# Attention phase: PSUM bank assignment of the output-transpose, max-transpose and output-projection stages, and the order of stages within a trip

A Trainium2 kernel in raw Bass, reviewed for correctness before it was run.

## The reference

~~~python
import numpy as np
import jax
import jax.numpy as jnp
def _softmax(x, axis=-1):
    return jax.nn.softmax(x, axis=axis)
def _gelu(x):
    return jax.nn.gelu(x, approximate=True)
def _silu(x):
    return jax.nn.silu(x)
def _sigmoid(x):
    return jax.nn.sigmoid(x)
def _layernorm(x, axis=-1, eps=1e-05):
    m = jnp.mean(x, axis=axis, keepdims=True)
    v = jnp.var(x, axis=axis, keepdims=True)
    return (x - m) / jnp.sqrt(v + eps)
def _scatter_add(tgt, idx, src, axis=0):
    return tgt.at[idx].add(src)
def _segment_sum(src, seg, n):
    return jax.ops.segment_sum(src, seg, n)
kernel_name = 'mk_xattn_ffn_d1_seqx_r4_2ed512'
def setup_inputs(seed: int=0):
    np.random.seed(seed)
    _w = jnp.asarray
    def _rec_inputs():
        import jax
        import jax.numpy as jnp
        _rk = jax.random.key(seed)
        x = 7.22e-05 + 1 * jax.random.normal(jax.random.fold_in(_rk, 1), (128, 128, 256), jnp.float32)
        _lenS = 128 - jax.random.randint(jax.random.fold_in(_rk, 7), (128,), 0, max(1, 128 // 4) + 1, jnp.int32)
        _lenS2 = 128 - jax.random.randint(jax.random.fold_in(_rk, 8), (128,), 0, max(1, 128 // 4) + 1, jnp.int32)
        _ctx_1024P = jax.random.normal(jax.random.fold_in(_rk, 11), (128, 16, 256), jnp.float32)
        _ctx_1024c = jax.random.dirichlet(jax.random.fold_in(_rk, 511), 0.3 * jnp.ones((16,), jnp.float32), (128, 128))
        _ctx_1024t = jnp.einsum('bsk,bkd->bsd', _ctx_1024c, _ctx_1024P)
        _ctx_1024t = _ctx_1024t * jax.lax.rsqrt(jnp.mean(jnp.square(_ctx_1024t)) + 1e-12) * 0.953939
        ctx_1024 = 4.13588e-05 + 0.999923 * (_ctx_1024t + 0.3 * jax.random.normal(jax.random.fold_in(_rk, 611), (128, 128, 256), jnp.float32))
        return (x, ctx_1024)
    x, ctx_1024 = _rec_inputs()
    def _L0_xattn_setup():
        import jax, jax.numpy as jnp
        import numpy as np
        EMB_DIM = 256
        NUM_HEADS = 16
        HEAD_DIM = EMB_DIM // NUM_HEADS
        key = jax.random.key(seed)
        ks = jax.random.split(key, 7)
        B, S, E = (4, 512, EMB_DIM)
        scale = 1.0 / np.sqrt(E)
        return {'q': jax.random.normal(ks[0], (B, S, E), dtype=jnp.float32), 'k': jax.random.normal(ks[1], (B, S, E), dtype=jnp.float32), 'v': jax.random.normal(ks[2], (B, S, E), dtype=jnp.float32), 'Wq': jax.random.normal(ks[3], (E, E), dtype=jnp.float32) * scale, 'Wk': jax.random.normal(ks[4], (E, E), dtype=jnp.float32) * scale, 'Wv': jax.random.normal(ks[5], (E, E), dtype=jnp.float32) * scale, 'Wo': jax.random.normal(ks[6], (E, E), dtype=jnp.float32) * scale}
    _L0_xattn_all = _L0_xattn_setup()
    _L0_xattn_in = {k: v for k, v in _L0_xattn_all.items() if k in ('Wq', 'Wk', 'Wv', 'Wo')}
    del _L0_xattn_all
    def _L0_ffn_setup():
        import jax, jax.numpy as jnp
        import numpy as np
        H_DIM, E_DIM = (256, 128)
        N_SHARED, N_ROUTED, TOP_K = (2, 16, 4)
        B, S = (4, 512)
        key = jax.random.key(seed)
        ks = jax.random.split(key, 6)
        sc = 1.0 / np.sqrt(H_DIM)
        ec = 1.0 / np.sqrt(E_DIM)
        return {'x': jax.random.normal(ks[0], (B, S, H_DIM), dtype=jnp.float32), 'shared_up': jax.random.uniform(ks[1], (N_SHARED, E_DIM, H_DIM), jnp.float32, -sc, sc), 'shared_down': jax.random.uniform(ks[2], (N_SHARED, H_DIM, E_DIM), jnp.float32, -ec, ec), 'routed_up': jax.random.uniform(ks[3], (N_ROUTED, E_DIM, H_DIM), jnp.float32, -sc, sc), 'routed_down': jax.random.uniform(ks[4], (N_ROUTED, H_DIM, E_DIM), jnp.float32, -ec, ec), 'router_w': jax.random.uniform(ks[5], (N_ROUTED, H_DIM), jnp.float32, -sc, sc)}
    _L0_ffn_all = _L0_ffn_setup()
    _L0_ffn_in = {k: v for k, v in _L0_ffn_all.items() if k in ('shared_up', 'shared_down', 'routed_up', 'routed_down', 'router_w')}
    del _L0_ffn_all
    return {'x': x, 'ctx_1024': ctx_1024, 'L0_xattn_Wq': _L0_xattn_in['Wq'], 'L0_xattn_Wk': _L0_xattn_in['Wk'], 'L0_xattn_Wv': _L0_xattn_in['Wv'], 'L0_xattn_Wo': _L0_xattn_in['Wo'], 'L0_ffn_shared_up': _L0_ffn_in['shared_up'], 'L0_ffn_shared_down': _L0_ffn_in['shared_down'], 'L0_ffn_routed_up': _L0_ffn_in['routed_up'], 'L0_ffn_routed_down': _L0_ffn_in['routed_down'], 'L0_ffn_router_w': _L0_ffn_in['router_w']}
def reference(x, ctx_1024, L0_xattn_Wq, L0_xattn_Wk, L0_xattn_Wv, L0_xattn_Wo, L0_ffn_shared_up, L0_ffn_shared_down, L0_ffn_routed_up, L0_ffn_routed_down, L0_ffn_router_w):
    import jax
    import jax.numpy as jnp
    def _L0_xattn_ref(q, k, v, Wq, Wk, Wv, Wo):
        import jax, jax.numpy as jnp
        import numpy as np
        EMB_DIM = 256
        NUM_HEADS = 16
        HEAD_DIM = EMB_DIM // NUM_HEADS
        B, S, E = q.shape
        H, D = (NUM_HEADS, HEAD_DIM)
        qh = (q @ Wq.T).reshape(B, S, H, D).transpose(0, 2, 1, 3)
        kh = (k @ Wk.T).reshape(B, S, H, D).transpose(0, 2, 1, 3)
        vh = (v @ Wv.T).reshape(B, S, H, D).transpose(0, 2, 1, 3)
        scores = jnp.einsum('bhse,bhte->bhst', qh, kh) / jnp.sqrt(jnp.float32(D))
        attn = jax.nn.softmax(scores, axis=-1)
        out = jnp.einsum('bhst,bhtd->bshd', attn, vh).reshape(B, S, E)
        return out @ Wo.T
    def _L0_ffn_ref(x, shared_up, shared_down, routed_up, routed_down, router_w):
        import jax, jax.numpy as jnp
        import numpy as np
        H_DIM, E_DIM = (256, 128)
        N_SHARED, N_ROUTED, TOP_K = (2, 16, 4)
        B, S = (4, 512)
        b, s, h = x.shape
        xt = x.reshape(-1, h)
        up_s = jnp.einsum('th,seh->tse', xt, shared_up)
        shared = jnp.einsum('tse,she->th', jax.nn.gelu(up_s, approximate=False), shared_down)
        probs = jax.nn.softmax(xt @ router_w.T, axis=-1)
        topk_p, topk_i = jax.lax.top_k(probs, TOP_K)
        gate = jnp.zeros_like(probs).at[jnp.arange(xt.shape[0])[:, None], topk_i].add(topk_p)
        up_r = jnp.einsum('th,reh->tre', xt, routed_up)
        act = jax.nn.gelu(up_r, approximate=False) * gate[:, :, None]
        routed = jnp.einsum('tre,rhe->th', act, routed_down)
        return (shared + routed).reshape(b, s, h)
    x = x + _L0_xattn_ref(_layernorm(x, axis=-1), ctx_1024, ctx_1024, L0_xattn_Wq, L0_xattn_Wk, L0_xattn_Wv, L0_xattn_Wo)
    x = x + _L0_ffn_ref(_layernorm(x, axis=-1), L0_ffn_shared_up, L0_ffn_shared_down, L0_ffn_routed_up, L0_ffn_routed_down, L0_ffn_router_w)
    return x
_drawn_inputs = setup_inputs
def setup_inputs(seed=0):
    import zlib
    import numpy as np
    out = dict(_drawn_inputs(seed))
    spreads = {}
    factors = {}
    for name, (base, spread) in spreads.items():
        noise = np.random.default_rng([zlib.crc32(name.encode()), seed]).standard_normal(out[name].shape)
        drawn = base * np.exp(spread * noise) if base else spread * noise
        out[name] = jnp.asarray(drawn.astype(out[name].dtype))
    for name, factor in factors.items():
        out[name] = (out[name] * factor).astype(out[name].dtype)
    return out
~~~

## The kernel before

This version passed the check below.

Parts that the change does not touch are left out, as marked.

~~~python
import concourse.bass as bass
from concourse import mybir
from contextlib import ExitStack
F32 = mybir.dt.float32
F32R = mybir.dt.float32r
BF16 = mybir.dt.bfloat16
I32 = mybir.dt.int32
ALU = mybir.AluOpType
ACT = mybir.ActivationFunctionType
AX = mybir.AxisListType
P = 128
B, S, E = 128, 128, 256
KC = E // P
NH, HD = 16, 16
GT = 4
G = B // GT
T = GT * P
NSH, NRT, TOPK, EH = 2, 16, 4, 128
NX = NSH + NRT
HW = 2 * HD
SCALE = 1.0 / HD ** 0.5
EPS = 1e-5
RT = 512
NT = (B * S * TOPK + NRT * (RT - 1)) // RT
SETS = -(-NT // 4)
SET = 4 * RT
NU = NT + G
W = E + 2 * NRT
AHEAD = 6
ATT_BANKS = {"S": [0, 1, 2, 3], "K0": [4], "K1": [6], "Q0": [4], "Q1": [6], "VA": [4], "VB": [6], "PV": [5], "OTR": [7],
             "MT": [5], "OT": [7], "XT": [1, 2], "XT2": [1, 2], "RL": [1], "RK": [1], "OP": [0], "ST": [4, 5, 6, 7]}
FFN_BANKS = {"TR": lambda u: [0, 1], "U": lambda r: [2 + r % 2], "DN": lambda u: [4 + 2 * (u % 2), 5 + 2 * (u % 2)]}
def attention_steps():
    out = [("LN1", 0), ("NA1", 0), ("XT", 0), ("K0", 0), ("K1", 0), ("Q0", 0), ("Q1", 0), ("VA", 0), ("VB", 0), ("VA", 1), ("VB", 1),
           ("LN1", 1), ("NA1", 1), ("XT", 1), ("S", 0), ("MT", 0), ("ST", 0)]
    for n in range(B):
        g, i = divmod(n, GT)
        first, second, third, after = {
            0: (("K0", g + 1), ("K1", g + 1), ("RK", g - 2), [("R2", g - 2)]),
            1: (("Q0", g + 1), ("Q1", g + 1), ("XT2", g - 1), [("LN1", g + 2)]),
            2: (("VA", 2 * g + 2), ("VB", 2 * g + 2), ("RL", g - 1), []),
            3: (("VA", 2 * g + 3), ("VB", 2 * g + 3), ("XT", g + 2), [("LN2", g), ("R1", g - 1), ("WS", g)])}[i]
        s = TOPK * (n - 2 * GT - 1)
        out += [("S", n + 1), ("SC", s), first, ("PV", n), ("SC", s + 1)]
        if i == 2:
            out.append(("NA1", g + 2))
        out += [second, ("OTR", n)]
        if i == 0:
            out.append(("NA2", g - 1))
        out += [("SC", s + 2), third, ("OT", n), ("SC", s + 3), ("MT", n + 1), ("OP", n), ("ST", n + 1)]
        out += after
    g = G
    out += [("RK", g - 2), ("R2", g - 2), ("NA2", g - 1), ("XT2", g - 1), ("RL", g - 1), ("R1", g - 1), ("RK", g - 1), ("R2", g - 1)]
    out += [("SC", k) for k in range(TOPK * (B - 2 * GT - 1), TOPK * B)]
    last = {"SC": TOPK * B, "S": B, "MT": B, "ST": B, "VA": 2 * G, "VB": 2 * G}
    return [(name, n) for name, n in out if 0 <= n < last.get(name, B if name in ("PV", "OTR", "OT", "OP") else G)]
def ffn_units():
    out = [("S", g) for g in range(AHEAD)]
    rest = G - AHEAD
    g = AHEAD
    for t in range(NT):
        out.append(("R", t))
        while g < G and (g - AHEAD + 1) * NT <= (t + 1) * (rest + 1):
            out.append(("S", g))
            g += 1
    return out
UNITS = ffn_units()
UPS = [(u, k) for u, (kind, _) in enumerate(UNITS) for k in range(1 if kind == "R" else NSH)]
BLOCK = {n: u for u, (kind, n) in enumerate(UNITS) if kind == "R"}
def ffn_steps():
    out, up = [], 0
# ... lines 72 to 86 left out
ATT = attention_steps()
FFN = ffn_steps()
def ordinals():
    count, seen = [0] * 8, {}
    for steps, banks in ((ATT, lambda name, n: ATT_BANKS.get(name, [])),
                         (FFN, lambda name, n: FFN_BANKS[name](n) if name in FFN_BANKS else [])):
        for name, n in steps:
# ... lines 94 to 97 left out
NTH = ordinals()
def program(nc, x, ctx_t, wq, wk, wv, wo, wall_in, rw, out):
    es = ExitStack()
    with es:
        def sem(name):
            return es.enter_context(nc.semaphore(name))
        def sb(name, shape, dt=F32):
            return es.enter_context(nc.sbuf_tensor(name, shape, dt))
        xs = nc.dram_tensor("xs", (SETS * SET, W), F32).ap()
        yt = nc.dram_tensor("yt", (B * S * TOPK + SET, E), F32).ap()
        x2d = nc.dram_tensor("x2d", (B * S, E), F32).ap()
        yd = nc.dram_tensor("yd", (B * S, E), F32).ap()
        td = nc.dram_tensor("td", (P, 2), I32).ap()
# ... lines 111 to 139 left out
        wall = routed.enter_context(nc.sbuf_tensor("wall", [P, NRT, 2, 2, E], F32R))
        early = ExitStack()
        def sa(name, shape, dt=F32):
            return early.enter_context(nc.sbuf_tensor(name, shape, dt))
# ... lines 144 to 170 left out
        def sc(name, shape, dt=F32):
            return late.enter_context(nc.sbuf_tensor(name, shape, dt))
# ... lines 173 to 186 left out
        gb = [es.enter_context(nc.sbuf_tensor(f"gb{k}", [P, GT, TOPK, E], F32)) for k in range(4)]
        rr = [es.enter_context(nc.sbuf_tensor(f"rr{k}", [P, GT, E], F32)) for k in range(4)]
        banks = [es.enter_context(nc.psum_tensor(f"A{b}", [P, 512], F32)) for b in range(8)]
# ... lines 190 to 215 left out
        def wait_filled(eng, b, stg, n):
            eng.wait_ge(fill[b], NTH[b, stg, n])
        def wait_drained(eng, b, stg, n):
            eng.wait_ge(drain[b], NTH[b, stg, n])
        def wait_free(eng, b, stg, n):
            wait(eng, drain[b], NTH[b, stg, n] - 1)
        def run(steps, parts):
            for name, n in steps:
# ... lines 224 to 230 left out
        def _(sp):
# ... lines 232 to 237 left out
            def LN1(g):
# ... lines 239 to 241 left out
                load_x(g)
            def VB(n):
                g, k = divmod(n, 2)
                if k == 1 and g + 2 < G:
                    wait_filled(sp, 6, "VB", n)
                    load_ctx(g + 2)
            def LN2(g):
                sp.wait_ge(y_ready, GT * (g + 1))
                sp.dma_start(token_rows(yd, g), xb[g % 4][:, :, :]).then_inc(y_kept[g % 4], 16)
                sp.wait_ge(xn2_ready, GT * (g + 1))
                sp.dma_start(token_rows(x2d, g), x2[g % 4][:, :, 0:E]).then_inc(x2_kept[g % 4], 16)
# ... lines 253 to 262 left out
            def load_weights(r):
                sp.dma_start(stage[r % 2][:, :, :, :], wall_in[:, NSH + r:NSH + r + 1, :, :]).then_inc(stage_in[r % 2], 16)
            load_x(0)
            load_ctx(0)
            for dst, src in ((wks, wk), (wqs, wq), (wvs, wv), (wos, wo)):
                sp.dma_start(dst[:, :, :], src.rearrange("(c p) n -> p c n", p=P)).then_inc(w_in, 16)
            sp.dma_start(wr[:, :, :], rw.rearrange("(c p) r -> p c r", p=P)).then_inc(w_in, 16)
            sp.dma_start(wsh[:, :, :, :], wall_in[:, 0:NSH, :, :]).then_inc(w_in, 16)
# ... lines 271 to 298 left out
            sp.wait_ge(table_out, 16)
            sp.dma_start(flat[0:1, :], td.rearrange("(o p) k -> o (p k)", o=1)).then_inc(table_in, 16)
            def DN(u):
                kind, n = UNITS[u]
# ... lines 303 to 341 left out
        def _(pe):
            mm, tr = nc.tensor.matmul, nc.tensor.transpose
            def project(b, w, c, src, cols=slice(0, T)):
                for k in range(KC):
                    ins = mm(banks[b][:, :], w[:, k, c * P:(c + 1) * P], src[:, k, cols], start=k == 0, stop=k == KC - 1)
                ins.then_inc(fill[b], 1)
            def K0(g):
                pe.wait_ge(ctx_in[g % 2], 16 * (g // 2 + 1))
                wait_free(pe, 4, "K0", g)
                project(4, wks, 0, cg[g % 2])
            def K1(g):
                wait_free(pe, 6, "K1", g)
                project(6, wks, 1, cg[g % 2])
            def Q0(g):
                wait_drained(pe, 1, "XT", g)
                wait_drained(pe, 2, "XT", g)
                wait_free(pe, 4, "Q0", g)
                project(4, wqs, 0, xt)
            def Q1(g):
                wait_free(pe, 6, "Q1", g)
                project(6, wqs, 1, xt)
            def values(n, half, b, stg):
# ... lines 364 to 366 left out
                for c in range(KC):
                    ins = mm(banks[b][:, 0:E], cg[g % 2][:, c, i * P:(i + 1) * P], wvs[:, c, :], start=c == 0, stop=c == KC - 1)
                ins.then_inc(fill[b], 1)
            def VA(n):
                values(n, 0, 4, "VA")
            def VB(n):
                values(n, 1, 6, "VB")
            def XT(g):
                wait_free(pe, 1, "XT", g)
                wait_free(pe, 2, "XT", g)
                for i in range(GT):
                    pe.wait_ge(xn_ready, g * GT + i + 1)
                    for c in range(KC):
                        ins = tr(banks[1 + c][:, i * P:(i + 1) * P], xn[:, i, c * P:(c + 1) * P], ident[:, :])
                        if i == GT - 1:
                            ins.then_inc(fill[1 + c], 1)
            def Sc(n):
                g, i = divmod(n, GT)
                if i == 0:
                    wait_drained(pe, 4, "K0", g)
                    wait_drained(pe, 6, "K1", g)
                    wait_drained(pe, 4, "Q0", g)
                    wait_drained(pe, 6, "Q1", g)
                for b in range(4):
                    wait_free(pe, b, "S", n)
                for c in range(KC):
                    for b in range(4):
                        rows = slice(32 * b, 32 * b + 32)
                        ins = mm(banks[b][:, c * 2 * P:(c + 1) * 2 * P], qt[g % 2][rows, c, i * P:(i + 1) * P],
                                 km[g % 2][rows, c, i, :, :].rearrange("p e n -> p (e n)"), start=True, stop=True)
                        if c == KC - 1:
                            ins.then_inc(fill[b], 1)
            def MT(n):
                pe.wait_ge(m_lo, n + 1)
                wait_free(pe, 5, "MT", n)
                tr(banks[5][:, 0:P], ms[n % 2][:, :, :].rearrange("p b k -> p (b k)"), ident[:, :])\
                    .then_inc(fill[5], 1)
            def ST(n):
                g, i = divmod(n, GT)
                wait_drained(pe, 5, "MT", n)
                for b in range(4):
                    wait_free(pe, 4 + b, "ST", n)
                for r in range(4):
                    c, e = divmod(r, 2)
                    for b in range(4):
                        rows = slice(32 * b, 32 * b + 32)
                        mm(banks[4 + b][:, r * P:(r + 1) * P], km[g % 2][rows, c, i, e, :], qt[g % 2][rows, c, i * P:(i + 1) * P],
                           start=True, stop=False)
                    for b in range(4):
                        rows = slice(32 * b, 32 * b + 32)
                        ins = mm(banks[4 + b][:, r * P:(r + 1) * P], sel[rows, r, :], mt[n % 2][rows, :], start=False, stop=True)
                        if r == 3:
                            ins.then_inc(fill[4 + b], 1)
            def PV(n):
                g, i = divmod(n, GT)
                stg = "VA" if i % 2 == 0 else "VB"
                wait_drained(pe, 4 if i % 2 == 0 else 6, stg, 2 * g + i // 2)
                wait_free(pe, 5, "PV", n)
                for b in range(4):
                    wait_drained(pe, 4 + b, "ST", n)
                    for q in range(4):
                        h = 4 * b + q
                        ins = mm(banks[5][32 * q:32 * q + 32, b * P:(b + 1) * P], vp[g % 2][:, i, h, :], pr[:, h, :],
                                 start=True, stop=True)
                ins.then_inc(fill[5], 1)
            def OTR(n):
                wait_drained(pe, 5, "PV", n)
                wait_free(pe, 7, "OTR", n)
                for b in range(4):
                    ins = tr(banks[7][:, b * P:(b + 1) * P], osb[:, b, :], ident[:, :])
                ins.then_inc(fill[7], 1)
            def OT(n):
                wait_drained(pe, 7, "OTR", n)
                flat = o[:, :, :].rearrange("p h d -> p (h d)")
                for c in range(KC):
                    ins = tr(banks[7][:, c * P:(c + 1) * P], flat[:, c * P:(c + 1) * P], ident[:, :])
                ins.then_inc(fill[7], 1)
            def OP(n):
                wait_drained(pe, 7, "OT", n)
                wait_free(pe, 0, "OP", n)
                for c in range(KC):
                    ins = mm(banks[0][:, 0:E], ot[:, c, :], wos[:, c, :], start=c == 0, stop=c == KC - 1)
                ins.then_inc(fill[0], 1)
            def XT2(g):
                wait_free(pe, 1, "XT2", g)
                wait_free(pe, 2, "XT2", g)
                for i in range(GT):
                    pe.wait_ge(xn2_ready, g * GT + i + 1)
                    for c in range(KC):
                        ins = tr(banks[1 + c][:, i * P:(i + 1) * P], x2[g % 4][:, i, c * P:(c + 1) * P], ident[:, :])
                        if i == GT - 1:
                            ins.then_inc(fill[1 + c], 1)
            def RL(g):
                wait_drained(pe, 1, "XT2", g)
                wait_drained(pe, 2, "XT2", g)
                wait_free(pe, 1, "RL", g)
                for i in range(GT):
                    for c in range(KC):
                        ins = mm(banks[1][:, i * NRT:(i + 1) * NRT], t32[:, c, i * P:(i + 1) * P], wr[:, c, :],
                                 start=c == 0, stop=c == KC - 1)
                ins.then_inc(fill[1], 1)
            def RK(g):
                pe.wait_ge(r_mask, g + 1)
                wait_free(pe, 1, "RK", g)
                m = gm[g % 2]
                mm(banks[1][:, 0:(GT + 1) * NRT], lowb[:, :], m[:, :, :].rearrange("p i r -> p (i r)"), start=True, stop=False)
                for i in range(GT):
                    ins = mm(banks[1][:, (i + 1) * NRT:(GT + 1) * NRT], oneb[:, :],
                             m[:, i:i + 1, :].broadcast_to([P, GT - i, NRT]), start=False, stop=i == GT - 1)
                ins.then_inc(fill[1], 1)
            pe.wait_ge(const_pool, 3)
            pe.wait_ge(const_set, 1)
            pe.wait_ge(w_in, 96)
            run(ATT, {"K0": K0, "K1": K1, "Q0": Q0, "Q1": Q1, "VA": VA, "VB": VB, "XT": XT, "S": Sc, "MT": MT, "ST": ST,
                      "PV": PV, "OTR": OTR, "OT": OT, "OP": OP, "XT2": XT2, "RL": RL, "RK": RK})
            def TR(u):
                pe.wait_ge(xr_in[u % 3], 16 * (u // 3 + 1))
                for c in range(KC):
                    wait_free(pe, c, "TR", u)
                for c in range(KC):
                    for q in range(GT):
                        ins = tr(banks[c][:, q * P:(q + 1) * P], xr[u % 3][:, q, c * P:(c + 1) * P], ident[:, :])
                    ins.then_inc(fill[c], 1)
            def U(r):
                u, part = UPS[r]
# ... lines 492 to 504 left out
                for k, (wgt, m) in enumerate(passes):
                    ins = mm(banks[b][:, :], wgt, m, start=k == 0, stop=k == len(passes) - 1)
                ins.then_inc(fill[b], 1)
            def DN(u):
                kind, n = UNITS[u]
# ... lines 510 to 518 left out
                for q in range(GT):
# ... lines 520 to 526 left out
                    for k, (h, w) in enumerate(passes):
                        ins = mm(dst, h, w, start=k == 0, stop=k == len(passes) - 1)
                    if q % 2 == 1:
                        ins.then_inc(fill[own[q // 2]], 1)
            run(FFN, {"TR": TR, "U": U, "DN": DN})
        @block.scalar
        def _(act_e):
            ac = nc.scalar.activation
            def keys(g, c, b, stg):
                wait_filled(act_e, b, stg, g)
                src = banks[b][:, :].rearrange("p (i t) -> p i t", i=GT)
                for e in range(2):
                    ins = ac(km[g % 2][:, c, :, e, :], src, ACT.Copy, scale=mask[:, e:e + 1])
                ins.then_inc(drain[b], 1)
            def K0(g):
                keys(g, 0, 4, "K0")
            def K1(g):
                keys(g, 1, 6, "K1")
            def Q0(g):
                wait_filled(act_e, 4, "Q0", g)
                ac(qt[g % 2][:, 0, :], banks[4][:, :], ACT.Copy).then_inc(drain[4], 1)
            def Q1(g):
                wait_filled(act_e, 6, "Q1", g)
                ac(qt[g % 2][:, 1, :], banks[6][:, :], ACT.Copy).then_inc(drain[6], 1)
            def XT(g):
                for c in range(KC):
                    wait_filled(act_e, 1 + c, "XT", g)
                    ac(xt[:, c, :], banks[1 + c][:, :], ACT.Copy).then_inc(drain[1 + c], 1)
            def XT2(g):
                for c in range(KC):
                    wait_filled(act_e, 1 + c, "XT2", g)
                    ac(t32[:, c, :], banks[1 + c][:, :], ACT.Copy).then_inc(drain[1 + c], 1)
            def ST(n):
                for b in range(4):
                    wait_filled(act_e, 4 + b, "ST", n)
                    ac(pr[:, 4 * b:4 * b + 4, :].rearrange("p h s -> p (h s)"), banks[4 + b][:, :], ACT.Exp, scale=SCALE)\
                        .then_inc(drain[4 + b], 1)
            def PV(n):
                wait_filled(act_e, 5, "PV", n)
                ac(osb[:, :, :].rearrange("p b s -> p (b s)"), banks[5][:, :], ACT.Copy).then_inc(drain[5], 1)
            def OT(n):
                wait_filled(act_e, 7, "OT", n)
                ac(ot[:, :, :].rearrange("p c s -> p (c s)"), banks[7][:, 0:E], ACT.Copy).then_inc(drain[7], 1)
            def R1(g):
                wait_drained(act_e, 1, "RL", g)
                wait(act_e, r1, 6 * g)
                ac(ex[:, :, :], ls[:, :, :], ACT.Exp).then_inc(r_exp, 1)
            def NA1(g):
                act_e.wait_ge(ln1_rs, g + 1)
                if g > 0:
                    wait_filled(act_e, 1, "XT", g - 1)
                    wait_filled(act_e, 2, "XT", g - 1)
                for i in range(GT):
                    ac(xn[:, i, :], xb[g % 4][:, i, :], ACT.Identity, bias=nb1[:, i:i + 1], scale=rs1[:, i:i + 1])\
                        .then_inc(xn_ready, 1)
            def NA2(g):
                act_e.wait_ge(ln2_rs, g + 1)
                wait(act_e, sent[g % 4], 16 * TOPK * GT * (g // 4))
                wait(act_e, x2_kept[g % 4], 16 * (g // 4))
                for i in range(GT):
                    ac(x2[g % 4][:, i, 0:E], xb[g % 4][:, i, :], ACT.Identity, bias=nb2[:, i:i + 1], scale=rs2[:, i:i + 1])\
                        .then_inc(xn2_ready, 1)
            act_e.wait_ge(const_set, 1)
            run(ATT, {"NA1": NA1, "NA2": NA2, "K0": K0, "K1": K1, "Q0": Q0, "Q1": Q1, "XT": XT, "XT2": XT2, "ST": ST, "PV": PV, "OT": OT, "R1": R1})
            def WC(t):
                if t == 0:
                    act_e.wait_ge(table_in, 16)
                if t >= 3:
                    wait_filled(act_e, FFN_BANKS["DN"](BLOCK[t - 3])[1], "DN", BLOCK[t - 3])
                k = 2 * (t % P) + t // P
                e = act_e.value_load(flat[0:1, k:k + 1], min_val=0, max_val=NRT - 1)
                ac(wt[t % 3][:, :, :, :].rearrange("p a b e -> p (a b e)"),
                   wall[:, bass.ds(e, 1), :, :, :].rearrange("p n a b e -> p (n a b e)"), ACT.Copy).then_inc(wc, 1)
            def TR(u):
                kind, n = UNITS[u]
                for c in range(KC):
                    wait_filled(act_e, c, "TR", u)
                    if kind == "R":
                        ac(xh[n % 2][:, c, :], banks[c][:, :], ACT.Copy).then_inc(x_hi, 1)
                    else:
                        ac(xf[n % 2][:, c, :], banks[c][:, :], ACT.Copy).then_inc(drain[c], 1)
            def U(r):
                u, part = UPS[r]
                kind, n = UNITS[u]
                b = banks[2 + r % 2]
                wait_filled(act_e, 2 + r % 2, "U", r)
                if kind == "R":
                    ac(b[:, :], b[:, :], ACT.Gelu).then_inc(gelu, 1)
                else:
                    ac(act[:, n % 2, part, :], b[:, :], ACT.Gelu).then_inc(drain[2 + r % 2], 1)
            def DN(u):
                kind, n = UNITS[u]
                if kind == "R":
                    b = FFN_BANKS["DN"](u)[0]
                    wait_filled(act_e, b, "DN", u)
                    act_e.wait_ge(paid, 2 * (n + 1))
                    wait(act_e, put[n % 4], 16 * GT * (n // 4))
                    for q in range(2):
                        ins = ac(yo[n % 4][:, q, :], banks[b][:, q * E:(q + 1) * E], ACT.Copy, scale=gt[:, n % 8, q:q + 1])
                    ins.then_inc(drain[b], 1)
            run(FFN, {"WC": WC, "TR": TR, "U": U, "DN": DN})
        @block.vector
        def _(dve):
            v = nc.vector
            v.memset(neg_half[:, :], -0.5)
            for k in range(2):
                v.memset(vp[k][:, :, :, :].rearrange("p i h w -> p (i h w)"), 0.0).then_inc(const_dve, 1)
                v.memset(ms[k][:, :, :].rearrange("p b k -> p (b k)"), 0.0)
                v.memset(gm[k][:, :, :], 0.0)
                for j in range(TOPK):
# ... lines 637 to 653 left out
            def LN1(g):
                dve.wait_ge(x_in[g % 2], 16 * (g // 2 + 1))
                for i in range(GT):
                    ins = v.bn_stats(st1[:, i, :], xb[g % 4][:, i, :])
                ins.then_inc(ln1_st, 1)
                dve.wait_ge(ln1_st, g + 1)
# ... lines 660 to 663 left out
            def values(n, half, b, stg):
                g, k = divmod(n, 2)
                wait_filled(dve, b, stg, n)
                v.tensor_copy(vp[g % 2][:, 2 * k + half, :, 0:HD], banks[b][:, 0:E].rearrange("p (h d) -> p h d", h=NH))\
                    .then_inc(drain[b], 1)
            def VA(n):
                values(n, 0, 4, "VA")
            def VB(n):
                values(n, 1, 6, "VB")
            def Sc(n):
                for b in range(4):
                    wait_filled(dve, b, "S", n)
                    v.reduce_max(ms[n % 2][:, b, 0:4], banks[b][:, :].rearrange("p (h t) -> p h t", h=4), AX.X)\
                        .then_inc(drain[b], 1)
                for b in range(4):
                    wait_drained(dve, b, "S", n)
                m4 = ms[n % 2][:, :, 0:4]
                bf = mb[:, :].rearrange("p (b r) -> p b r", b=4)
                v.tensor_copy(bf, m4).then_inc(m_hi, 1)
                dve.wait_ge(m_hi, n + 1)
                v.tensor_tensor(ms[n % 2][:, :, 4:8], m4, bf, ALU.subtract).then_inc(m_lo, 1)
            def OTR(n):
                wait_filled(dve, 7, "OTR", n)
                src = banks[7][:, :].rearrange("p (h w) -> p h w", h=NH)
                v.reciprocal(rd[:, :], src[:, :, HD]).then_inc(rd_ready, 1)
                dve.wait_ge(rd_ready, n + 1)
                v.tensor_tensor(o[:, :, :], src[:, :, 0:HD], rd[:, :].unsqueeze(2).broadcast_to([P, NH, HD]), ALU.mult)\
                    .then_inc(drain[7], 1)
            def MT(n):
                wait_filled(dve, 5, "MT", n)
                v.tensor_copy(mt[n % 2][:, :], banks[5][:, 0:P]).then_inc(drain[5], 1)
            def OP(n):
                g, i = divmod(n, GT)
                wait_filled(dve, 0, "OP", n)
                v.tensor_tensor(xb[g % 4][:, i, :], banks[0][:, 0:E], xb[g % 4][:, i, :], ALU.add).then_inc(drain[0], 1)
                wait_drained(dve, 0, "OP", n)
                v.bn_stats(st2[:, i, :], xb[g % 4][:, i, :]).then_inc(y_ready, 1)
            def LN2(g):
                dve.wait_ge(y_ready, GT * (g + 1))
                wait(dve, ln2_rs, g)
                for i in range(GT):
                    ins = v.bn_aggr(mv2[:, i, :], st2[:, i, :])
                ins.then_inc(ln2_mv, 1)
            def RL(g):
                lg = banks[1][:, 0:GT * NRT].rearrange("p (i r) -> p i r", i=GT)
                wait_filled(dve, 1, "RL", g)
                v.reduce_max(lmax[:, :], lg, AX.X).then_inc(r_max, 1)
                dve.wait_ge(r_max, g + 1)
                v.tensor_tensor(ls[:, :, :], lg, lmax[:, :].unsqueeze(2).broadcast_to([P, GT, NRT]), ALU.subtract)\
                    .then_inc(drain[1], 1)
            def payload(g):
                return x2[g % 4][:, :, E:W].rearrange("p i (r c) -> p i r c", c=2)
            def R1(g):
                done = [6 * g]
                def link(ins):
                    done[0] += 1
                    ins.then_inc(r1, 1)
# ... lines 721 to 735 left out
            def R2(g):
                done = [10 * g]
                def link(ins):
                    done[0] += 1
                    ins.then_inc(r2, 1)
                    dve.wait_ge(r2, done[0])
                wait_filled(dve, 1, "RK", g)
                rk = banks[1][:, 0:(GT + 1) * NRT].rearrange("p (i r) -> p i r", i=GT + 1)
                each = [P, GT, NRT]
                link(v.tensor_tensor(key[:, :, :], rk[:, 0:GT, :], base[:, :].unsqueeze(1).broadcast_to(each), ALU.add))
                v.tensor_tensor(base[:, :], rk[:, GT, :], base[:, :], ALU.add).then_inc(drain[1], 1)
                wait_drained(dve, 1, "RK", g)
                v.tensor_tensor(over[:, :, :], key[:, :, :], bound[:, :].unsqueeze(1).broadcast_to(each), ALU.is_ge)
                link(v.tensor_tensor(cross[:, :], base[:, :], bound[:, :], ALU.is_gt))
                link(v.tensor_tensor_scan(taken[:, 1:1 + NRT], one16[:, :], cross[:, :], taken[:, 0:1], ALU.mult, ALU.add))
                v.tensor_tensor(pages[:, g, :], taken[:, 1:1 + NRT], cross[:, :], ALU.mult)
                link(v.scalar_tensor_tensor(move[:, :], taken[:, 0:NRT], float(RT), bound[:, :], ALU.mult, ALU.subtract))
# ... lines 753 to 789 left out
            def TR(u):
                kind, n = UNITS[u]
                for c in range(KC if kind == "R" else 0):
                    dve.wait_ge(x_hi, KC * n + c + 1)
                    v.tensor_tensor(xl[n % 2][:, c, :], banks[c][:, :], xh[n % 2][:, c, :].bitcast(F32), ALU.subtract)\
                        .then_inc(drain[c], 1)
            def U(r):
                u, part = UPS[r]
                kind, n = UNITS[u]
                b = 2 + r % 2
                if kind == "R":
# ... lines 801 to 803 left out
                    v.tensor_tensor(hl[:, n % 4, :], banks[b][:, :], hh[:, n % 4, :].bitcast(F32), ALU.subtract)\
                        .then_inc(drain[b], 1)
            def DN(u):
                kind, n = UNITS[u]
                own = FFN_BANKS["DN"](u)
                if kind == "R":
# ... lines 810 to 812 left out
                    for q in range(2, 4):
                        ins = v.tensor_scalar(yo[n % 4][:, q, :], banks[own[1]][:, (q - 2) * E:(q - 1) * E],
                                              gt[:, n % 8, q:q + 1], None, ALU.mult)
                    ins.then_inc(drain[own[1]], 1)
                else:
                    dve.wait_ge(yr_in[n % 2], 16 * (n // 2 + 1))
                    for k, b in enumerate(own):
                        wait_filled(dve, b, "DN", u)
                        y2 = yr[n % 2][:, 2 * k:2 * k + 2, :].rearrange("p q e -> p (q e)")
                        v.tensor_tensor(y2, banks[b][:, :], y2, ALU.add).then_inc(drain[b], 1)
            run(FFN, {"TR": TR, "U": U, "DN": DN})
            for g in range(G):
# ... lines 825 to 827 left out
                pair = [gb[p][:, :, k:k + 2, :].rearrange("p i k e -> p i (k e)") for k in (0, 2)]
                v.tensor_tensor(pair[0], pair[0], pair[1], ALU.add).then_inc(add_done, 1)
                dve.wait_ge(add_done, 2 * g + 1)
                v.tensor_tensor(rr[p][:, :, :], rr[p][:, :, :], gb[p][:, :, 0, :], ALU.add).then_inc(add_done, 1)
                dve.wait_ge(add_done, 2 * g + 2)
                v.tensor_tensor(rr[p][:, :, :], rr[p][:, :, :], gb[p][:, :, 1, :], ALU.add).then_inc(added, 1)
        @block.gpsimd
        def _(pool):
            q = nc.gpsimd
            q.memset(ident[:, :], 0.0).then_inc(pool_set, 1)
            q.memset(lower[:, :], 1.0).then_inc(pool_set, 1)
            q.memset(sel32[:, :, :], 0.0).then_inc(pool_set, 1)
# ... lines 840 to 848 left out
            pool.wait_ge(pool_set, 4)
            q.affine_select(out=ident[:, :], in_=ident[:, :], compare_op=ALU.not_equal, fill=1.0,
                            base=0, pattern=[[-1, P]], channel_multiplier=1).then_inc(const_pool, 1)
            q.affine_select(out=lower[:, :], in_=lower[:, :], compare_op=ALU.is_gt, fill=0.0,
                            base=0, pattern=[[1, P]], channel_multiplier=-1).then_inc(const_pool, 1)
            for k in range(8):
                q.affine_select(out=sel32[:, :, :], in_=sel32[:, :, :], compare_op=ALU.not_equal, fill=-1.0,
                                base=-(32 * (k // 2) + 4 * (k % 2)), pattern=[[-1, 4], [0, P]], channel_multiplier=1)\
                    .then_inc(pool_set if k < 7 else const_pool, 1)
                if k < 7:
                    pool.wait_ge(pool_set, 5 + k)
            def LN1(g):
                pool.wait_ge(ln1_mv, g + 1)
                wait(pool, xn_ready, GT * g)
                q.tensor_scalar(ve1[:, :], mv1[:, :, 1], EPS, None, ALU.add).then_inc(ln1_ve, 1)
                q.tensor_scalar(ng1[:, :], mv1[:, :, 0], -1.0, None, ALU.mult).then_inc(ln1_ve, 1)
                pool.wait_ge(ln1_ve, 2 * (g + 1))
                q.tensor_tensor(rs1[:, :], ve1[:, :], neg_half[:, :], ALU.pow).then_inc(ln1_pw, 1)
                pool.wait_ge(ln1_pw, g + 1)
                q.tensor_tensor(nb1[:, :], ng1[:, :], rs1[:, :], ALU.mult).then_inc(ln1_rs, 1)
            def LN2(g):
                pool.wait_ge(ln2_mv, g + 1)
                wait(pool, xn2_ready, GT * g)
                q.tensor_scalar(ve2[:, :], mv2[:, :, 1], EPS, None, ALU.add).then_inc(ln2_ve, 1)
                q.tensor_scalar(ng2[:, :], mv2[:, :, 0], -1.0, None, ALU.mult).then_inc(ln2_ve, 1)
                pool.wait_ge(ln2_ve, 2 * (g + 1))
                q.tensor_tensor(rs2[:, :], ve2[:, :], neg_half[:, :], ALU.pow).then_inc(ln2_pw, 1)
                pool.wait_ge(ln2_pw, g + 1)
                q.tensor_tensor(nb2[:, :], ng2[:, :], rs2[:, :], ALU.mult).then_inc(ln2_rs, 1)
            def SC(s):
                n, k = divmod(s, TOPK)
                g, i = divmod(n, GT)
                if s % (GT * TOPK) == 0:
                    for j in range(5) if g == 0 else [g + 4]:
                        pool.wait_ge(emptied[j % 4], 32 * (j // 4 + 1))
                pool.wait_ge(rows_set, 2 * (g + 1))
                pool.wait_ge(r2, 10 * (g + 1))
                pool.wait_ge(xn2_ready, GT * (g + 1))
                at = n + 2 * GT + 1
                if at < B - 1:
                    b, stage, m = ((3, "S", at + 1), (5, "PV", at), (7, "OTR", at), (7, "OT", at))[k]
                    wait_filled(pool, b, stage, m)
                q.indirect_dma_start(xs, bass.IndirectOffsetOnAxis(ap=idx[:, n, k:k + 1], axis=0),
                                     x2[g % 4][:, i, :], None).then_inc(sent[g % 4], 16)
            pool.wait_ge(const_dve, 3)
            run(ATT, {"LN1": LN1, "LN2": LN2, "SC": SC})
            def PAY(t):
                u = BLOCK[t]
                pool.wait_ge(xr_in[u % 3], 16 * (u // 3 + 1))
                if t == 0:
                    pool.wait_ge(table_in, 16)
                wait(pool, put[t % 4], 16 * GT * (t // 4 - 1))
                k = 2 * (t % P) + t // P
                e = pool.value_load(flat[0:1, k:k + 1], min_val=0, max_val=NRT - 1)
                pay = xr[u % 3][:, :, E:W].rearrange("p q (r c) -> p c q r", c=2)
                q.tensor_copy(gt[:, t % 8, :].unsqueeze(2), pay[:, 0, :, bass.ds(e, 1)]).then_inc(paid, 1)
                q.tensor_copy(ix[:, t % 8, :].unsqueeze(2), pay[:, 1, :, bass.ds(e, 1)]).then_inc(paid, 1)
            def DN(u):
                kind, n = UNITS[u]
                if kind == "R":
                    for b in FFN_BANKS["DN"](u):
                        wait_drained(pool, b, "DN", u)
# ... lines 911 to 933 left out
def kernel(**inputs):
# ... lines 935 to 941 left out
    args = [nc.dram_tensor(f"in_{k}", a.shape, mybir.dt.from_np(a.dtype), kind="ExternalInput").ap()
            for k, a in arrays.items()]
    out = nc.dram_tensor("out", (B, S, E), F32, kind="ExternalOutput").ap()
# ... lines 945 to 948 left out
~~~

## The change

The change takes `OTR` and `OT` off bank 7 and `MT` off bank 5, so that the score-transpose stage `ST` shares its four banks with fewer stages. `OTR` and `OT` move to bank 0, and `MT` and `OP` move to bank 3, both of which are idle once the row maxima of `S` have been read. The projection named `first` now runs ahead of `S(n+1)`, and `ST(n+1)` runs ahead of `OP(n)`. `ST` issues its first four matmuls before it waits for the transposed maxima, so TensorE has work while VectorE copies them.

~~~diff
--- before.py
+++ after.py
@@ -26,10 +26,10 @@
 SET = 4 * RT
 NU = NT + G
 W = E + 2 * NRT
 AHEAD = 6
-ATT_BANKS = {"S": [0, 1, 2, 3], "K0": [4], "K1": [6], "Q0": [4], "Q1": [6], "VA": [4], "VB": [6], "PV": [5], "OTR": [7],
-             "MT": [5], "OT": [7], "XT": [1, 2], "XT2": [1, 2], "RL": [1], "RK": [1], "OP": [0], "ST": [4, 5, 6, 7]}
+ATT_BANKS = {"S": [0, 1, 2, 3], "K0": [4], "K1": [6], "Q0": [4], "Q1": [6], "VA": [4], "VB": [6], "PV": [5], "OTR": [0],
+             "MT": [3], "OT": [0], "XT": [1, 2], "XT2": [1, 2], "RL": [1], "RK": [1], "OP": [3], "ST": [4, 5, 6, 7]}
 FFN_BANKS = {"TR": lambda u: [0, 1], "U": lambda r: [2 + r % 2], "DN": lambda u: [4 + 2 * (u % 2), 5 + 2 * (u % 2)]}
 def attention_steps():
     out = [("LN1", 0), ("NA1", 0), ("XT", 0), ("K0", 0), ("K1", 0), ("Q0", 0), ("Q1", 0), ("VA", 0), ("VB", 0), ("VA", 1), ("VB", 1),
            ("LN1", 1), ("NA1", 1), ("XT", 1), ("S", 0), ("MT", 0), ("ST", 0)]
@@ -40,15 +40,15 @@
             1: (("Q0", g + 1), ("Q1", g + 1), ("XT2", g - 1), [("LN1", g + 2)]),
             2: (("VA", 2 * g + 2), ("VB", 2 * g + 2), ("RL", g - 1), []),
             3: (("VA", 2 * g + 3), ("VB", 2 * g + 3), ("XT", g + 2), [("LN2", g), ("R1", g - 1), ("WS", g)])}[i]
         s = TOPK * (n - 2 * GT - 1)
-        out += [("S", n + 1), ("SC", s), first, ("PV", n), ("SC", s + 1)]
+        out += [first, ("S", n + 1), ("SC", s), ("PV", n), ("SC", s + 1)]
         if i == 2:
             out.append(("NA1", g + 2))
         out += [second, ("OTR", n)]
         if i == 0:
             out.append(("NA2", g - 1))
-        out += [("SC", s + 2), third, ("OT", n), ("SC", s + 3), ("MT", n + 1), ("OP", n), ("ST", n + 1)]
+        out += [("SC", s + 2), third, ("OT", n), ("SC", s + 3), ("MT", n + 1), ("ST", n + 1), ("OP", n)]
         out += after
     g = G
     out += [("RK", g - 2), ("R2", g - 2), ("NA2", g - 1), ("XT2", g - 1), ("RL", g - 1), ("R1", g - 1), ("RK", g - 1), ("R2", g - 1)]
     out += [("SC", k) for k in range(TOPK * (B - 2 * GT - 1), TOPK * B)]
@@ -397,22 +397,23 @@
                         if c == KC - 1:
                             ins.then_inc(fill[b], 1)
             def MT(n):
                 pe.wait_ge(m_lo, n + 1)
-                wait_free(pe, 5, "MT", n)
-                tr(banks[5][:, 0:P], ms[n % 2][:, :, :].rearrange("p b k -> p (b k)"), ident[:, :])\
-                    .then_inc(fill[5], 1)
+                wait_free(pe, 3, "MT", n)
+                tr(banks[3][:, 0:P], ms[n % 2][:, :, :].rearrange("p b k -> p (b k)"), ident[:, :])\
+                    .then_inc(fill[3], 1)
             def ST(n):
                 g, i = divmod(n, GT)
-                wait_drained(pe, 5, "MT", n)
                 for b in range(4):
                     wait_free(pe, 4 + b, "ST", n)
                 for r in range(4):
                     c, e = divmod(r, 2)
                     for b in range(4):
                         rows = slice(32 * b, 32 * b + 32)
                         mm(banks[4 + b][:, r * P:(r + 1) * P], km[g % 2][rows, c, i, e, :], qt[g % 2][rows, c, i * P:(i + 1) * P],
                            start=True, stop=False)
+                    if r == 0:
+                        wait_drained(pe, 3, "MT", n)
                     for b in range(4):
                         rows = slice(32 * b, 32 * b + 32)
                         ins = mm(banks[4 + b][:, r * P:(r + 1) * P], sel[rows, r, :], mt[n % 2][rows, :], start=False, stop=True)
                         if r == 3:
@@ -430,24 +431,24 @@
                                  start=True, stop=True)
                 ins.then_inc(fill[5], 1)
             def OTR(n):
                 wait_drained(pe, 5, "PV", n)
-                wait_free(pe, 7, "OTR", n)
+                wait_free(pe, 0, "OTR", n)
                 for b in range(4):
-                    ins = tr(banks[7][:, b * P:(b + 1) * P], osb[:, b, :], ident[:, :])
-                ins.then_inc(fill[7], 1)
+                    ins = tr(banks[0][:, b * P:(b + 1) * P], osb[:, b, :], ident[:, :])
+                ins.then_inc(fill[0], 1)
             def OT(n):
-                wait_drained(pe, 7, "OTR", n)
+                wait_drained(pe, 0, "OTR", n)
                 flat = o[:, :, :].rearrange("p h d -> p (h d)")
                 for c in range(KC):
-                    ins = tr(banks[7][:, c * P:(c + 1) * P], flat[:, c * P:(c + 1) * P], ident[:, :])
-                ins.then_inc(fill[7], 1)
+                    ins = tr(banks[0][:, c * P:(c + 1) * P], flat[:, c * P:(c + 1) * P], ident[:, :])
+                ins.then_inc(fill[0], 1)
             def OP(n):
-                wait_drained(pe, 7, "OT", n)
-                wait_free(pe, 0, "OP", n)
+                wait_drained(pe, 0, "OT", n)
+                wait_free(pe, 3, "OP", n)
                 for c in range(KC):
-                    ins = mm(banks[0][:, 0:E], ot[:, c, :], wos[:, c, :], start=c == 0, stop=c == KC - 1)
-                ins.then_inc(fill[0], 1)
+                    ins = mm(banks[3][:, 0:E], ot[:, c, :], wos[:, c, :], start=c == 0, stop=c == KC - 1)
+                ins.then_inc(fill[3], 1)
             def XT2(g):
                 wait_free(pe, 1, "XT2", g)
                 wait_free(pe, 2, "XT2", g)
                 for i in range(GT):
@@ -564,10 +565,10 @@
             def PV(n):
                 wait_filled(act_e, 5, "PV", n)
                 ac(osb[:, :, :].rearrange("p b s -> p (b s)"), banks[5][:, :], ACT.Copy).then_inc(drain[5], 1)
             def OT(n):
-                wait_filled(act_e, 7, "OT", n)
-                ac(ot[:, :, :].rearrange("p c s -> p (c s)"), banks[7][:, 0:E], ACT.Copy).then_inc(drain[7], 1)
+                wait_filled(act_e, 0, "OT", n)
+                ac(ot[:, :, :].rearrange("p c s -> p (c s)"), banks[0][:, 0:E], ACT.Copy).then_inc(drain[0], 1)
             def R1(g):
                 wait_drained(act_e, 1, "RL", g)
                 wait(act_e, r1, 6 * g)
                 ac(ex[:, :, :], ls[:, :, :], ACT.Exp).then_inc(r_exp, 1)
@@ -682,22 +683,22 @@
                 v.tensor_copy(bf, m4).then_inc(m_hi, 1)
                 dve.wait_ge(m_hi, n + 1)
                 v.tensor_tensor(ms[n % 2][:, :, 4:8], m4, bf, ALU.subtract).then_inc(m_lo, 1)
             def OTR(n):
-                wait_filled(dve, 7, "OTR", n)
-                src = banks[7][:, :].rearrange("p (h w) -> p h w", h=NH)
+                wait_filled(dve, 0, "OTR", n)
+                src = banks[0][:, :].rearrange("p (h w) -> p h w", h=NH)
                 v.reciprocal(rd[:, :], src[:, :, HD]).then_inc(rd_ready, 1)
                 dve.wait_ge(rd_ready, n + 1)
                 v.tensor_tensor(o[:, :, :], src[:, :, 0:HD], rd[:, :].unsqueeze(2).broadcast_to([P, NH, HD]), ALU.mult)\
-                    .then_inc(drain[7], 1)
+                    .then_inc(drain[0], 1)
             def MT(n):
-                wait_filled(dve, 5, "MT", n)
-                v.tensor_copy(mt[n % 2][:, :], banks[5][:, 0:P]).then_inc(drain[5], 1)
+                wait_filled(dve, 3, "MT", n)
+                v.tensor_copy(mt[n % 2][:, :], banks[3][:, 0:P]).then_inc(drain[3], 1)
             def OP(n):
                 g, i = divmod(n, GT)
-                wait_filled(dve, 0, "OP", n)
-                v.tensor_tensor(xb[g % 4][:, i, :], banks[0][:, 0:E], xb[g % 4][:, i, :], ALU.add).then_inc(drain[0], 1)
-                wait_drained(dve, 0, "OP", n)
+                wait_filled(dve, 3, "OP", n)
+                v.tensor_tensor(xb[g % 4][:, i, :], banks[3][:, 0:E], xb[g % 4][:, i, :], ALU.add).then_inc(drain[3], 1)
+                wait_drained(dve, 3, "OP", n)
                 v.bn_stats(st2[:, i, :], xb[g % 4][:, i, :]).then_inc(y_ready, 1)
             def LN2(g):
                 dve.wait_ge(y_ready, GT * (g + 1))
                 wait(dve, ln2_rs, g)
@@ -885,9 +886,9 @@
                 pool.wait_ge(r2, 10 * (g + 1))
                 pool.wait_ge(xn2_ready, GT * (g + 1))
                 at = n + 2 * GT + 1
                 if at < B - 1:
-                    b, stage, m = ((3, "S", at + 1), (5, "PV", at), (7, "OTR", at), (7, "OT", at))[k]
+                    b, stage, m = ((3, "S", at + 1), (5, "PV", at), (0, "OTR", at), (0, "OT", at))[k]
                     wait_filled(pool, b, stage, m)
                 q.indirect_dma_start(xs, bass.IndirectOffsetOnAxis(ap=idx[:, n, k:k + 1], axis=0),
                                      x2[g % 4][:, i, :], None).then_inc(sent[g % 4], 16)
             pool.wait_ge(const_dve, 3)
~~~

## The check

The check is the build for the chip, then a run in the instruction-level simulator with its race detector on. The run must end, and the outputs must be finite and agree with the reference within bounds. The ways it can end:

A. it passes
B. a data race: two accesses to the same memory (SBUF, PSUM or DRAM) that nothing orders, a PSUM bank conflict among them
C. a semaphore race: a wait that different increments can meet, or an increment or clear that is not ordered with a wait and can change what the wait sees
D. deadlock or hang: instructions wait on each other for ever, whether the build finds the cycle, the simulator stops, or the run times out
E. NaN or inf turns up in an output or on the way
F. wrong values: finite, but they differ from the reference by more than the check allows
G. a read of memory that was never written or still holds another tile's data, or an access out of bounds
H. the build refuses the kernel: no space, an operand or instruction that the hardware rules do not allow, or a check of the builder such as low-precision accumulation
I. the chip stops the program with an error

## The review, before the run

All engines walk one list, `ATT`, and `ordinals()` counts each bank's uses from that list and `ATT_BANKS`. A reorder therefore renumbers every wait consistently. What remains is whether each handler names its new bank, and whether an old bank wait gave an ordering that is now lost.

**Bank 0, new users OTR and OT.** The ordinals are S(0)=1, then in trip n S(n+1)=3n+2, OTR(n)=3n+3 and OT(n)=3n+4.
- `OTR` waits `wait_free(pe, 0, "OTR", n)`, which is the VectorE drain of S(n+1).
- `OT` has no `wait_free`, but `wait_drained(pe, 0, "OTR", n)` is the same value because nothing uses bank 0 between the two. `third` uses only banks 1 and 2.
- S(n+2) waits 3n+4, which is ScalarE's drain of `OT`.
- `drain[0]` now has two incrementing engines. PE waits for each drain before the next fill, so no wait can be met by the wrong increment.

**Bank 3, new users MT and OP.** The ordinals are S(0)=1, MT(0)=2, then S(n+1)=3n+3, MT(n+1)=3n+4 and OP(n)=3n+5.
- `MT` waits for S(n+1) drained, and for `m_lo`.
- `OP` waits for MT(n+1) drained, and S(n+2) waits for OP(n) drained.
- VectorE performs all three drains, in the list's order. It already ran MT(n+1) before OP(n).

**Banks 4 to 7.** Bank 5 is now ST(0)=1, PV(n)=2n+2, ST(n+1)=2n+3, and bank 7 holds only `ST`. Every fill still follows a `wait_free`. The Trainium skill's PSUM page asks for engines to be kept apart by bank, and these waits do that.

**The wait moved inside `ST`.** The four r=0 matmuls that run early read only `km` and `qt`, whose drains `Sc` awaited at i==0. The first read of `mt` comes after `wait_drained(pe, 3, "MT", n)`. The `start=True` of r=1 still follows the closing matmul of r=0, so clearing written-bits loses no partial sum.

**SBUF buffers, where an implied ordering could vanish.**
- `pr`: ScalarE's ST(n+1) writes after `fill[4+b]`, which PE posts after PV(n). The Trainium skill's TensorE page says matmuls complete in program order.
- `ot`: OP(n) reads it later than before, but the next write waits for the fill of OT(n+1), behind OP(n) on PE.
- `o`, `osb`: rewritten only after the fill of OTR(n+1) and PV(n+1), behind their PE readers.
- `mt[n % 2]`, `ms[n % 2]`: the next writer of a slot waits for a fill behind ST(n) and MT(n).
- `km`, `qt`, `vp`: K0(g+1) in trip 4g overwrites the group g-1 slot, last read by ST(4g-1) in trip 4g-2. Moving `first` one place leaves that margin. `PV` read the same `vp` slot last in trip 4g-1, before VA(2g+2) in trip 4g+2.

**Deadlock.** Each wait refers to an earlier list entry, or to an earlier part of the same entry, apart from SP's wait for `xn2_ready` in `LN2(g)`, which `NA2(g)` meets later in the list; nothing that `NA2(g)` needs stands behind that wait on SP. ST(n+1) needs MT(n+1), which needs S(n+1). OP(n) needs OT(n), then MT(n+1) drained. `SC` names `(0, "OTR", at)` and `(0, "OT", at)`, both before their `SC` in the list; SC(s) still follows S(n+1).

**End of the phase.** S, MT and ST at n=128 are filtered out. Banks 0 and 3 each end at 384, and TR(0) on bank 0 waits for 384 drains. The final `RK` and `R2` still follow OP(127) on PE and VectorE, so the handover of reused SBUF keeps its order.

**Shapes and numerics.** Widths are unchanged: 512, 256 and 128 fp32 columns, each within one bank. Transposes and `OP` write what they write before they are read. The arithmetic and its dtypes are unchanged.

The place that deserves the least trust is the omitted code, such as the SP handover. A stale `(7, "OT")` or `(0, "OP")` key there would fail the lookup in `NTH`. Every visible use has been converted.

Chances: A 92%, B 2%, C 1%, D 2%, E 0.5%, F 1%, G 0.5%, H 1%, I 0%.

Forecast: A

## The result

The version passed the check. It also gave the right result on a Trainium2 chip.

## Why

The run shows that the version passes and gives the right result on a chip. The reasons below come from reading the code. No variant with a wait removed was run.

**The renumbering.** `ordinals()` derives each bank's use numbers from `ATT` and `ATT_BANKS`, and `run(ATT, ...)` drives the engines from the same list. The reorder and the new bank map therefore change fill, drain and free waits together. A handler left on an old bank would have broken this. For example, `OTR` on PE still writing `banks[7]` while VectorE reads `banks[0]` would leave the reader on another stage's data. That slip was not run.

**Bank 0.** Counted from the list, S(0) is use 1. In each trip n but the last, which has no S, S(n+1) is 3n+2, OTR(n) is 3n+3 and OT(n) is 3n+4.
- For n=0, `wait_free(pe, 0, "OTR", n)` asks for two drains, which are VectorE's drains of S(0) and S(1).
- `wait_drained(pe, 0, "OTR", n)` then asks for three before `OT` overwrites the bank. `OT` has no `wait_free`, and this line does its work only because no stage between `OTR` and `OT` uses bank 0. The `third` stages use banks 1 and 2.
- S(2) is use 5 and waits for four drains, the last of them ScalarE's `drain[0]` from `OT`.

VectorE and ScalarE both increment `drain[0]`. PE fills the bank again only after the previous drain, so a threshold cannot be reached by a later use's increment.

**Bank 3.** S(0) is 1 and MT(0) is 2. Then, in each trip but the last, which has no S or MT, S(n+1) is 3n+3, MT(n+1) is 3n+4 and OP(n) is 3n+5. `wait_free(pe, 3, "MT", n)` holds the transpose until the row maxima have been read. `wait_free(pe, 3, "OP", n)` holds the projection until `mt` has been copied out. The MT-before-OP order in the list is the same on PE and on VectorE. Had only one of them followed it, each could have waited for the other. That is not run.

**The wait moved inside `ST`.** The r=0 matmuls issued before it read `km` and `qt`, which `Sc` waited for at `i == 0`. The first read of `mt[n % 2]` stands after `wait_drained(pe, 3, "MT", n)`. Placed one inner loop later, that wait would have left this read unordered against VectorE's copy; not run. The matmul order is unchanged, so each `start=True` in a bank still follows the `stop=True` of the column group before it.

**Reused SBUF.** `first` moved ahead of `S(n+1)`. K0(g+1) in trip 4g overwrites the slot of group g-1, whose last reader, ST(4g-1), ran in trip 4g-2. For `ot`, OP(n) now reads after ST(n+1). ScalarE's next write waits for the fill of OT(n+1), which PE issues after OP(n). For `pr`, ScalarE's write for ST(n+1) waits for fills that PE posts after PV(n).

**The pacing waits in `SC`.** Here `at` equals the trip number. `(0, "OTR", at)` and `(0, "OT", at)` both stand earlier in the list than the `SC` entry that waits for them.

**Not settled.** Parts of several handlers and of the FFN phase are left out, so the waits there are known to hold only from the pass and the chip run. No timing is shown, so the evidence does not say whether the new order is faster.

## On a chip

The check's race detector counts a PSUM bank conflict among its faults, and the version passed it. Two engines that meet in one PSUM bank and quadrant on silicon raise an error, and the colliding reader mostly gets wrong data, by the Trainium skill's page "PSUM — Partial Sum Buffer". Here a run on a Trainium2 chip gave the right result, which agrees with the drain waits in the code. How many chip runs were made, and how long they took, is not shown.

## The review in hindsight

The review forecast A, and the result is A. The deciding step was the count of uses on banks 0 and 3, above all the remark that `OT` has no `wait_free` but that its wait for the drain of `OTR` "is the same value because nothing uses bank 0 between the two". That closed the one place among the moved stages where the usual guard is absent. Its other useful step was to ask what the old bank waits had ordered by implication, and to find a fill wait for `pr`, `ot`, `o`, `osb`, `ms` and `mt`.

One flaw is real but small. "Every fill still follows a `wait_free`" is stated for banks 4 to 7 with counts for bank 5 alone and a remark that bank 7 holds only `ST`. Bank 4 can be counted too: K0(0), Q0(0), VA(0), VA(1) and ST(0) are uses 1 to 5, K0(1) is 6 and ST(1) is 7, so K0(1) waits for ScalarE's exponent of ST(0). The sentence also reaches `values`, whose PE wait cannot be read in the printed code.

## What to carry to other kernels

When stages move between PSUM banks, list each bank's uses in order and check that every new use waits for the drain of the use just before it, whichever engine makes that drain. Where a stage has no free-wait of its own, check that no other stage of that bank stands between it and the wait it relies on. When a stage is reordered or a wait moves into a loop, check each SBUF buffer it reads for the next writer, and check that the first read of the awaited data still follows the wait. A use numbering derived from one shared list keeps the thresholds in step, but the bank named in each handler must still be checked by hand.
